# A change to a kernel

A Trainium2 kernel in raw Bass. Each change is traced through the code before it is run; then its result is given, and at the end why.

## The inputs

From the reference program:

~~~python
kernel_name = 'mk_early_fusion_embed_d1_tok_img256_r4_a2ace6'
~~~

The reference program's inputs, by name, type and shape:

~~~text
x: float32 [8, 64, 64, 64]
x_txt: int32 [8, 128]
L0_tok_Wq: float32 [64, 64]
L0_tok_bq: float32 [64]
L0_tok_Wk: float32 [64, 64]
L0_tok_bk: float32 [64]
L0_tok_Wv: float32 [64, 64]
L0_tok_bv: float32 [64]
L0_tok_Wo: float32 [64, 64]
L0_tok_bo: float32 [64]
L0_txt_shared_embedding: float32 [12504, 64]
L0_txt_hash_weights_table: float32 [25000, 2]
L0_attn_Wf: float32 [64, 512]
L0_attn_Uf: float32 [128, 512]
L0_attn_bf: float32 [512]
L0_attn_Wb: float32 [64, 512]
L0_attn_Ub: float32 [128, 512]
L0_attn_bb: float32 [512]
L0_attn_Wd: float32 [256, 512]
L0_attn_Ud: float32 [128, 512]
L0_attn_bd: float32 [512]
L0_attn_Wo: float32 [128, 64]
L0_attn_bo: float32 [64]
L0_ffn_attention_mask: float32 [8, 1, 1, 1024]
L0_ffn_wr: float32 [64, 1]
L0_ffn_br: float32 [1]
L0_ffn_w1: float32 [64, 256]
L0_ffn_b1: float32 [256]
L0_ffn_w2: float32 [256, 64]
L0_ffn_b2: float32 [64]
~~~

## The kernel

This version passes the check below. Parts that the changes do not touch are left out, as marked.

~~~python
from contextlib import ExitStack
import concourse.bass as bass
from concourse import mybir
F32 = mybir.dt.float32
F16 = mybir.dt.float16
BF16 = mybir.dt.bfloat16
I32 = mybir.dt.int32
ALU = mybir.AluOpType
ACT = mybir.ActivationFunctionType
AX = mybir.AxisListType
B, D, W = 8, 64, 64
GS, NH = 8, 8
T_IMG, T_TXT = (W // GS) ** 2, 128
T = T_IMG + T_TXT
HID = 128
PAIRS = B // 2
STRIPS = W // GS
SC = GS * B
TOK = T * B
CH_T = 16
CC = CH_T * B
CHUNKS = T // CH_T
TXT_CHUNKS = T_TXT // CH_T
IMG_CHUNKS = T_IMG // CH_T
HALF = T // 2
KEEP = max(1, int(0.5 * T)) - 1
EPS = 1e-5
HASH_P, HASH_M, HASH_IC = 100003, 12500, 4
HASH_A = (12345, 20011)
HASH_B = (6789, 54321)
VOCAB = 25000
# ... lines 32 to 37 stand in the diff
NEG = -30000.0
ROOT_MAGIC = float(0x5f3759df)
GELU_C, GELU_S = 0.044715, 0.7978845608028654
PA = {}
_at = 0
# ... lines 43 to 49 stand in the diff
PA_FIRST = PA["Uf"][0]
# ... lines 51 to 57 stand in the diff
def build(nc, x, ids, table, hashw, packa, packb, out):
    with ExitStack() as ctx:
        def sb(name, shape, dt=F32):
            return ctx.enter_context(nc.sbuf_tensor(name, shape, dt))
        def psum(name):
            return ctx.enter_context(nc.psum_tensor(name, [128, 512], F32))
        def sem(name):
            return ctx.enter_context(nc.semaphore(name))
        ca = sb("ca", [128, PA_N])
        cb = sb("cb", [65, PB_N])
        def A(name, rows=128):
            return ca[0:rows, PA[name][0]:PA[name][1]]
        def Bc(name, rows=D):
            return cb[0:rows, PB[name][0]:PB[name][1]]
# ... lines 72 to 98 left out
        hidx = sb("hidx", [128, 2 * B], I32)
        widx = sb("widx", [128, B], I32)
        emb = sb("emb", [128, 2, B, D])
# ... lines 102 to 127 stand in the diff
        sq = sb("sq", [D, CC])
        cen = sb("cen", [D, CC])
        var, var_nh, rstd, rt, ru, three_half = [sb(n, [128, 1]) for n in ("var", "var_nh", "rstd", "rt", "ru", "three_half")]
# ... lines 131 to 147 left out
        zA, zB, p_small, p_a, p_b, p_x0, p_x1, p_t = [psum(n) for n in (
            "zA", "zB", "p_small", "p_a", "p_b", "p_x0", "p_x1", "p_t")]
        p_x = [p_x0, p_x1]
# ... lines 151 to 183 stand in the diff
            return wcol[:, 8 * j:8 * j + 8].rearrange("p (o b) -> p o b", o=1).broadcast_to([HALF, n, B])
        def tb(ap):
# ... lines 186 to 196 left out
        def _(sp):
# ... lines 198 to 211 left out
            store(sp, 0)
            store(sp, 2)
# ... lines 214 to 229 stand in the diff
                done[0] += 1
                ins.then_inc(S["hash"], 1)
                pool.wait_ge(S["hash"], done[0])
# ... lines 233 to 259 left out
            pool.tensor_copy(hidx[:, :], hp[:, :]).then_inc(S["hidx"], 1)
            pool.tensor_scalar(widx[:, :], idf[:, :], float(VOCAB - 1), None, ALU.min).then_inc(S["hidx"], 1)
# ... lines 262 to 272 left out
            wd = [0]
            def w_(ins):
                wd[0] += 1
                ins.then_inc(S["weights"], 1)
            def settle():
                pool.wait_ge(S["weights"], wd[0])
            def g_block(ap, n):
                return ap.rearrange("p (n c) -> p n c", n=n)[:, :, 0:128]
            pool.wait_ge(s_cl, 16)
            pool.wait_ge(s_cb, 16)
# ... lines 283 to 291 stand in the diff
            w_(pool.tensor_scalar(A("Wo"), A("Wo"), 1.0 / H_SCALE, None, ALU.mult))
# ... lines 293 to 310 stand in the diff
                pool.tensor_tensor(emb[:, k, :, :], emb[:, k, :, :],
                                   hwt[:, :, k:k + 1].broadcast_to([128, B, D]), ALU.mult).then_inc(S["txt"], 1)
            pool.wait_ge(S["txt"], 2)
            pool.tensor_tensor(txt[:, :, :], emb[:, 0, :, :], emb[:, 1, :, :], ALU.add).then_inc(S["txt"], 1)
            def each(ap):
                return ap[:, :].rearrange("p (b o) -> p b o", o=1).broadcast_to([128, B, D])
            pool.wait_ge(S["tsum"], 1)
            pool.tensor_scalar(tmean[:, :], tmean[:, :], 1.0 / D, None, ALU.mult).then_inc(S["tmean"], 1)
            pool.wait_ge(S["tmean"], 1)
            pool.tensor_tensor(txtn[:, :, :], txt[:, :, :], each(tmean), ALU.subtract).then_inc(S["tcen"], 1)
            pool.wait_ge(S["tcen"], 1)
            pool.tensor_tensor(txt_sq[:, :, :], txtn[:, :, :], txtn[:, :, :], ALU.mult).then_inc(S["tsq"], 1)
            pool.wait_ge(S["tseed"], 1)
            for r in range(3):
                for m, (o, a, b, op) in enumerate(((tr1, troot, troot, ALU.mult), (tr2, tr1, tv_nh, ALU.mult),
# ... lines 326 to 332 stand in the diff
            def newton(k):
                pool.wait_ge(S["vseed"], k + 1)
# ... lines 335 to 343 left out
            pool.tensor_tensor(tb(tie[1]), tb(equal[1]), earlier(0, HALF), ALU.mult).then_inc(S["pool_beats"], 1)
        @block.tensor
# ... lines 346 to 358 stand in the diff
                if not first:
                    pe.wait_ge(xt_copied[e], (3 - 2 * e) * m)
# ... lines 361 to 364 left out
            def query(m):
                pe.wait_ge(S["qsum"], m + 1)
                mm(p_small[:, 0:32], A("wq"), qsum[:, bass.ds(m * 32, 32)]).then_inc(S["qp_mm"], 1)
# ... lines 368 to 398 left out
            def context(n):
                pe.wait_ge(S["y"], n + 1)
# ... lines 401 to 406 stand in the diff
                last.then_inc(S["o_mm"], 1)
            def strips(n, u, first):
# ... lines 409 to 433 left out
            pe.wait_ge(S["h1"], STRIPS - 2)
            context(STRIPS - 2)
            pe.wait_ge(xt_copied[0], 3 * STRIPS)
            pe.wait_ge(xt_copied[1], STRIPS)
            pe.wait_ge(S["txt"], 3)
            for b in range(B):
                last = pe.transpose(p_x[b // 4][0:D, (b % 4) * 128:(b % 4) * 128 + 128], txt[:, b, :], A("ident"))
# ... lines 441 to 449 stand in the diff
                    last = mm(p_t[:, k * CC:k * CC + CC], rcol[:, k:k + 1].broadcast_to([128, 128]), A("ident"))
                last.then_inc(S["bc_mm"], 1)
            probs_out(STRIPS - 1)
            pe.wait_ge(s_cb, 16)
            pe.wait_ge(S["h1"], 2 * EARLY)
            centre(0, EARLY)
            attn_out(STRIPS - 2)
            pixel_sums(STRIPS - 1, 1, None)
            pe.wait_ge(S["sq"], 1)
            variances(0, EARLY)
# ... lines 460 to 551 stand in the diff
            def mlp(u, k):
                if u == 1:
                    mm(p_t[0:D, 0:CC], A("Wo"), hist[:, :]).then_inc(S["f_mm"], 1)
                elif u == 2:
                    pe.wait_ge(S["h2"], k + 1)
                    mm(p_small[:, 0:CC], Bc("center"), h2[:, :]).then_inc(S["fcen"], 1)
                elif u == 3:
                    pe.wait_ge(S["fsq"], k + 1)
                    mm(p_a[:, 0:1], sq[:, :], Bc("mean")[:, 0:1]).then_inc(S["fvar"], 1)
# ... lines 561 to 567 left out
                elif u == 9:
                    mm(p_a[:, 256:256 + CC], Bc("wr", 65), xn[:, :]).then_inc(S["r_mm"], 1)
# ... lines 570 to 572 left out
                elif u == 12:
                    mm(p_x1[:, 0:CC], A("w2b"), ug[:, 128:256], start=False).then_inc(S["y2_mm"], 1)
                elif u == 13:
                    pe.wait_ge(S["bt"], k + 1)
                    pe.wait_ge(S["at"], k + 1)
# ... lines 578 to 589 stand in the diff
                for b in range(B):
                    last = pe.transpose(p_t[0:HALF, 256 + 8 * hf + b:256 + 8 * hf + b + 1], rivals[:, hf, :, b],
                                        A("ident", 1)[:, 0:1])
                last.then_inc(S["wc_mm"], 1)
            dec_body(0, False)
# ... lines 595 to 601 stand in the diff
                    rival_weights(1)
            pe.wait_ge(S["ab"], CHUNKS)
# ... lines 604 to 611 left out
        def _(act):
# ... lines 613 to 634 left out
            def sums(n):
                act.wait_ge(S["y_mm"], n + 1)
                act.wait_ge(S["rsum"], n + 1)
                for j in range(4):
                    last = act.activation(yrow[:, j * 128:j * 128 + 128], zA[:, j * 128:j * 128 + 128], ACT.Copy,
                                          scale=rsum[:, j:j + 1])
# ... lines 641 to 669 left out
            def squares(q, c0, c1):
                act.wait_ge(S["cen"], q)
# ... lines 672 to 678 stand in the diff
            act.copy(tcols[:, 4:8, :], p_x1[0:D, :].rearrange("d (b t) -> d b t", b=4)).then_inc(S["tt_copy"], 1)
# ... lines 680 to 724 stand in the diff
                    act.activation(sq[:, :], p_small[0:D, 0:CC], ACT.Square).then_inc(S["fsq"], 1)
                    act.copy(cen[:, :], p_small[0:D, 0:CC]).then_inc(S["cenc"], 1)
                elif u == 7:
                    act.wait_ge(S["u_mm"], 2 * k + 2)
                    act.activation(usq[:, :], p_b[:, 0:256], ACT.Square).then_inc(S["usq"], 1)
                elif u == 8:
                    act.wait_ge(S["r_mm"], k + 1)
                    act.copy(wrow[:, bass.ds(k * CC, CC)], p_a[:, 256:256 + CC]).then_inc(S["wrow"], 1)
                elif u == 9:
                    act.wait_ge(S["uin2"], k + 1)
                    act.activation(uth[:, :], uin2[:, :], ACT.Tanh, scale=GELU_S).then_inc(S["uth"], 1)
                elif u == 12:
                    act.wait_ge(S["ab_mm"], k + 1)
# ... lines 738 to 744 stand in the diff
            with act.Fori(1, CHUNKS) as k:
                dec_body(k, True)
            for u in range(CH_T):
                mlp(u, CHUNKS - 1)
            store(act, 1)
# ... lines 750 to 758 stand in the diff
                for p in range(PAIRS):
                    last = v.tensor_reduce(qsum[:, bass.ds(m * 32 + p * GS, GS)],
# ... lines 761 to 792 left out
            def tokens(n, o=zB):
                v.wait_ge(S["o_mm"], n + 1)
                v.tensor_scalar(h1T[:, bass.ds(n * SC, SC)].rearrange("d (g p e) -> d e p g", p=PAIRS, e=2),
                                o[0:D, 0:64].rearrange("d (e p g) -> d e p g", e=2, p=PAIRS),
                                Bc("bo"), None, ALU.add).then_inc(S["h1"], 1)
# ... lines 798 to 812 left out
            v.tensor_scalar(A("wq"), A("wq"), 1.0 / (GS * GS), None, ALU.mult).then_inc(S["wq"], 1)
# ... lines 814 to 827 left out
                v.tensor_reduce(tvar[:, :], txt_sq[:, :, :], AX.X, ALU.add).then_inc(S["tvar"], 1)
                v.wait_ge(S["tvar"], 1)
                v.tensor_scalar(tvar[:, :], tvar[:, :], 1.0 / D, EPS, ALU.mult, ALU.add).then_inc(S["tvar"], 1)
# ... lines 831 to 837 left out
            v.wait_ge(S["txt"], 3)
            v.tensor_reduce(tmean[:, :], txt[:, :, :], AX.X, ALU.add).then_inc(S["tsum"], 1)
            strips(STRIPS - 2, 0, 0, True, text_variances)
            v.wait_ge(S["tt_mm"], 1)
            v.tensor_copy(tcols[:, 0:4, :], p_x0[0:D, :].rearrange("d (b t) -> d b t", b=4)).then_inc(S["tt_copy"], 1)
            rd = [0]
            def r_(ins):
                rd[0] += 1
# ... lines 846 to 856 stand in the diff
                r_(v.tensor_scalar(rcol[:, c].bitcast(I32), rtmp[:, c].bitcast(I32), -1.0, ROOT_MAGIC, ALU.mult, ALU.add))
                root()
            def root_better(c0, c1):
# ... lines 860 to 864 left out
                r_(v.scalar_tensor_tensor(rcol[:, c], rtmp[:, c], 1.5, rcol[:, c], ALU.add, ALU.mult))
                root()
# ... lines 867 to 919 stand in the diff
            enc_body(CHUNKS - 1, False)
            v.wait_ge(S["lat"], 1)
            v.scalar_tensor_tensor(zc[:, :].rearrange("p (g b) -> p g b", g=4), p_t[:, 0:32].rearrange("p (g b) -> p g b", g=4),
# ... lines 923 to 931 stand in the diff
            v.tensor_tensor(zcs[1][:, :], zc[:, :], zcs[0][:, :], ALU.subtract).then_inc(S["zcs"], 1)
            def mlp(u, k):
                if u == 0:
                    v.wait_ge(S["f_mm"], k + 1)
                    v.scalar_tensor_tensor(h2[:, :], p_t[0:D, 0:CC], Bc("boA"), h1T[:, bass.ds(k * CC, CC)], ALU.add,
                                           ALU.add).then_inc(S["h2"], 1)
# ... lines 938 to 953 left out
                    v.tensor_tensor(parts[0:D, :], h2[:, :], xn[0:D, :], ALU.add).then_inc(S["at"], 1)
# ... lines 955 to 957 left out
                elif u == 8:
                    v.wait_ge(S["uin"], k + 1)
                    v.tensor_tensor(uin2[:, :], uin[:, :], p_b[:, 0:256], ALU.mult).then_inc(S["uin2"], 1)
                elif u == 9:
                    v.wait_ge(S["uth"], k + 1)
                    v.scalar_tensor_tensor(ug[:, :], uth[:, :], 1.0, p_b[:, 0:256], ALU.add, ALU.mult).then_inc(S["ug"], 1)
                elif u == 11:
                    v.wait_ge(S["y2_mm"], k + 1)
                    v.wait_ge(S["wrow"], k + 1)
                    v.scalar_tensor_tensor(parts[D:128, :], p_x1[D:128, 0:CC], A("b2")[D:128, :],
# ... lines 968 to 978 stand in the diff
                v.wait_ge(S["wc_mm"], hf + 1)
                v.tensor_copy(wcol[:, 8 * hf:8 * hf + 8], p_t[0:HALF, 256 + 8 * hf:256 + 8 * hf + 8]).then_inc(S["wcol"], 1)
# ... lines 981 to 1021 left out
def kernel(**inputs):
# ... lines 1023 to 1026 left out
    inp = {k: np.asarray(v) for k, v in inputs.items()}
    pa, pb = np.zeros((128, PA_N), f), np.zeros((65, PB_N), f)
    def put(name, val):
        val = np.asarray(val, f)
        pa[:val.shape[0], PA[name][0]:PA[name][1]] = val
    def putb(name, val):
        val = np.asarray(val, f)
        pb[:val.shape[0], PB[name][0]:PB[name][1]] = val
# ... lines 1035 to 1039 left out
    def gates(m):
        m = m.reshape(m.shape[0], 4, HID)
        return np.concatenate([m[:, k] for k in (2, 1, 0, 3)], axis=1)
# ... lines 1043 to 1063 left out
    wd = gates(inp["L0_attn_Wd"])
# ... lines 1065 to 1071 left out
    putb("center", np.tile(np.eye(D) - 1.0 / D, 2))
    putb("mean", np.full((D, 128), 1.0 / D))
# ... lines 1074 to 1081 stand in the diff
        "x": np.ascontiguousarray(inp["x"]),
        "ids": np.ascontiguousarray(inp["x_txt"].T),
# ... lines 1084 to 1094 left out
~~~

## The check

Each version is built for the chip and then run in the instruction-level simulator with its race detector on. The run must end, and the outputs must be finite and agree with the reference within bounds. A version can fail by a data race, a semaphore race, a deadlock, NaN or inf, wrong values, a read of memory that it has not written, or a refusal by the build. The simulator fills memory that was never written with NaN and refuses most reads of bytes that still belong to an earlier tile.

## Change 1, to the kernel above

~~~diff
--- before.py
+++ after.py
@@ -32,6 +32,8 @@
 DIGIT = 128
 H_SCALE = 2.0 ** 15
 U_SCALE = 2.0 ** 4
+X_SCALE = 2.0 ** 12
+W_SCALE = H_SCALE * U_SCALE / X_SCALE
 SEED_SCALE = 2.0 ** 5
 SEED_IDENT = H_SCALE * U_SCALE / SEED_SCALE
 Z_ACT = 0.5 / (H_SCALE * U_SCALE)
@@ -43,7 +45,8 @@
 for _name, _n in (("ident", 128), ("wq", 128), ("wk", 128), ("wv", 128), ("wo0", D), ("wo1", D), ("res0", D), ("res1", D),
                   ("headmask", 16), ("groupmask", 512), ("bq", 1), ("bv", 1),
                   ("Uf", 512), ("Ub", 512), ("Ud", 512), ("Wd0", 512), ("Wd1", 512), ("bd", 4),
-                  ("Wo", D), ("w2a", 128), ("w2b", 128), ("b2", 1), ("before", HALF)):
+                  ("Wo", D), ("w2a", 128), ("w2b", 128), ("b2", 1), ("before", HALF),
+                  ("Wx2", 1024), ("Wxb", 1024)):
     PA[_name] = (_at, _at + _n)
     _at += _n
 PA_N = _at
@@ -51,7 +54,7 @@
 PB = {}
 _at = 0
 for _name, _n in (("center", 128), ("mean", 128), ("bo", 1), ("boA", 1),
-                  ("Wf", 512), ("Wb", 512), ("w1", 256), ("wr", 128)):
+                  ("w1", 256), ("wr", 128)):
     PB[_name] = (_at, _at + _n)
     _at += _n
 PB_N = _at
@@ -102,26 +105,30 @@
         hwt = sb("hwt", [128, B, 2])
         txt = sb("txt", [128, B, D])
         sqT = sb("sqT", [D, T_IMG * B])
-        spread = sb("spread", [D, T_IMG * B])
+        spread = sb("spread", [128, T_IMG * B])
+        xs = sb("xs", [128, T_IMG * B])
         vcol, vhalf, rcol, rtmp = [sb(n, [128, IMG_CHUNKS]) for n in ("vcol", "vhalf", "rcol", "rtmp")]
         txtn = sb("txtn", [128, B, D])
+        txt2 = sb("txt2", [128, B, 2, D])
         txt_sq = sb("txt_sq", [128, B, D])
         tmean, tvar, tv_nh, troot, tr1, tr2, t_three = [sb(n, [128, B]) for n in (
             "tmean", "tvar", "tv_nh", "troot", "tr1", "tr2", "t_three")]
-        xnT = sb("xnT", [65, TOK])
-        seeds = [sb(f"seeds{p}", [128, 2 * CH_T * 32], F16) for p in range(2)]
+        XK = sb("XK", [128, TOK], F16)
+        XC = sb("XC", [128, TOK], F16)
+        WK = sb("WK", [128, 2 * 512], F16)
+        WC = sb("WC", [128, 2 * 512], F16)
         ident16 = sb("ident16", [128, 128], F16)
         Ua = sb("Ua", [128, 3 * 512], F16)
         Ul = sb("Ul", [128, 3 * 512], F16)
         Wda = sb("Wda", [128, 2 * 512], F16)
         Wdl = sb("Wdl", [128, 2 * 512], F16)
-        G = sb("G", [128, 2, 5, 16])
-        prod = sb("prod", [128, 2, 16])
-        osc = sb("osc", [128, 16])
-        tc = sb("tc", [128, 16])
-        H = sb("H", [128, 16])
-        ha = sb("ha", [128, 16], F16)
-        hb = sb("hb", [128, 16], F16)
+        G = [sb(f"G{d}", [128, 2, 5, B]) for d in range(2)]
+        prod = [sb(f"prod{d}", [128, 2, B]) for d in range(2)]
+        osc = [sb(f"osc{d}", [128, B]) for d in range(2)]
+        tc = [sb(f"tc{d}", [128, B]) for d in range(2)]
+        H = [sb(f"H{d}", [128, B]) for d in range(2)]
+        ha = [sb(f"ha{d}", [128, B], F16) for d in range(2)]
+        hb = [sb(f"hb{d}", [128, B], F16) for d in range(2)]
         zc = sb("zc", [128, 32])
         zcs = [sb(f"zcs{p}", [128, 32], F16) for p in range(2)]
         hist = sb("hist", [128, CC])
@@ -151,33 +158,29 @@
         s_ca, s_cl, s_cb, s_ids = sem("s_ca"), sem("s_cl"), sem("s_cb"), sem("s_ids")
         s_x = [sem("s_x0"), sem("s_x1")]
         xt_copied = [sem("xt_copied0"), sem("xt_copied1")]
-        proj = [sem("proj_f"), sem("proj_b")]
+        L = {n: [sem(f"s_{n}{d}") for d in range(2)] for n in (
+            "zgfi zo gates ogate prod cell osc tanhc ha hfull hb".split())}
         S = {n: sem("s_" + n) for n in (
             "xr qsum qp_mm qp qm qk_mm qk score_mm score negmax exp rsum xt_mm pt_mm pt y_mm yrow yt_mm y c_mm cmask ctxv ctxb "
-            "o_mm h1 wq cen sq var root bc_mm xnT seed_a seed_b hash hidx gath txt tt_mm tt_copy weights memset "
-            "tsum tmean tcen tsq tvar tseed tnewton txtn tn_mm tn_copy spread zgfi zgfi_back zo gates ogate prod cell osc tanhc ha hfull hb first_h wd lat zc zcs "
+            "o_mm h1 wq cen sq var root bc_mm xs xk_img x_img xk_txt xc_txt x_txt hash hidx gath txt tt_mm tt_copy weights memset "
+            "tsum tmean tcen tsq tvar tseed tnewton txtn tn_mm spread first_h wd lat zc zcs "
             "f_mm h2 fcen fsq cenc fvar varp vseed newton fbc xn "
             "r_mm wrow u_mm usq uin uin2 uth ug y2_mm bt at ab_mm ab wc_mm wcol equal beats pool_beats rank keep fin out"
         ).split()}
         block = ctx.enter_context(nc.Block())
         x_dram = x.rearrange("(p two) c (g w) h -> g (two c) p (w h)", two=2, w=GS)
-        WEIGHTS = 18
+        WEIGHTS = 23
         ROOTS = 13
         EARLY = IMG_CHUNKS - 1
         xt_bank, XT_ORDER = (p_x0, p_x1, p_a, zA), (2, 0, 1, 3)
-        tncols = xnT[0:D, T_IMG * B:TOK].rearrange("d (t b) -> d b t", b=B)
+        def xcols(tile, rows, j):
+            return tile[rows, T_IMG * B:TOK].rearrange("d (t b) -> d b t", b=B)[:, 4 * j:4 * j + 4, :]
+        def tn_bank(rows, j):
+            return p_x[j][rows, :].rearrange("d (b t) -> d b t", b=4)
+        UP, DOWN = slice(0, D), slice(D, 128)
         tcols = h1T[:, T_IMG * B:TOK].rearrange("d (t b) -> d b t", b=B)
         z_bank = (zA, p_a)
-        def seed_at(d, u):
-            return (d * CH_T + (u if d == 0 else CH_T - 1 - u)) * 32
-        def half_tokens(h, d):
-            return (h if d == 0 else 1 - h) * CH_T // 2
-        def seed_half(part, h, d):
-            at_ = (d * CH_T + half_tokens(h, d)) * 32
-            return seeds[part][:, at_:at_ + CH_T // 2 * 32].rearrange("p (t g b) -> p g t b", g=4, b=B)
-        def proj_half(h, d):
-            t0 = half_tokens(h, d)
-            return p_x[d][:, :].rearrange("p (g t b) -> p g t b", g=4, b=B)[:, :, t0:t0 + CH_T // 2, :]
+        o_bank = (zB, p_small)
         def own(i):
             return wrow[0:HALF, i * HALF * B:(i + 1) * HALF * B].rearrange("p (t b) -> p t b", b=B)
         def rival(j, n):
@@ -214,16 +217,17 @@
             sp.wait_ge(S["out"], 16 * CHUNKS // STORE_CHUNKS)
         @block.gpsimd
         def _(pool):
-            pool.memset(G[:, :, 0:4, :], 0.0).then_inc(S["gates"], 1)
-            pool.memset(G[:, :, 4, :], 0.0).then_inc(S["ogate"], 1)
-            pool.memset(ha[:, :], 0.0).then_inc(S["ha"], 1)
-            pool.memset(hb[:, :], 0.0).then_inc(S["hb"], 1)
+            for d in range(2):
+                pool.memset(G[d][:, :, 0:4, :], 0.0).then_inc(L["gates"][d], 1)
+                pool.memset(G[d][:, :, 4, :], 0.0).then_inc(L["ogate"][d], 1)
+                pool.memset(ha[d][:, :], 0.0).then_inc(L["ha"][d], 1)
+                pool.memset(hb[d][:, :], 0.0).then_inc(L["hb"][d], 1)
             pool.memset(three_half[:, :], 1.5).then_inc(S["memset"], 1)
             pool.memset(t_three[:, :], 1.5).then_inc(S["memset"], 1)
             pool.memset(ones16[:, :], 1.0).then_inc(S["memset"], 1)
             pool.wait_ge(S["memset"], 3)
             pool.memset(xn[64:65, :], 1.0).then_inc(S["memset"], 1)
-            pool.memset(xnT[64:65, :], 1.0).then_inc(S["memset"], 1)
+            pool.memset(XC[DOWN, :], X_SCALE).then_inc(S["memset"], 1)
             pool.wait_ge(S["memset"], 5)
             done = [0]
             def h_(ins):
@@ -283,9 +287,10 @@
             pool.wait_ge(s_ca, 16)
             Uall = ca[:, PA["Uf"][0]:PA["Ud"][1]]
             Wdall = ca[:, PA["Wd0"][0]:PA["Wd1"][1]]
-            Win = cb[:, PB["Wf"][0]:PB["Wb"][1]]
+            Wx2, Wxb = A("Wx2"), A("Wxb")
             w2all = ca[:, PA["w2a"][0]:PA["w2b"][1]]
-            w_(pool.tensor_scalar(Win, Win, SEED_SCALE, None, ALU.mult))
+            w_(pool.tensor_scalar(Wx2, Wx2, W_SCALE, None, ALU.mult))
+            w_(pool.tensor_scalar(Wxb, Wxb, W_SCALE, None, ALU.mult))
             w_(pool.tensor_scalar(Uall, Uall, U_SCALE, None, ALU.mult))
             w_(pool.tensor_scalar(Wdall, Wdall, U_SCALE, None, ALU.mult))
             w_(pool.tensor_scalar(A("bd"), A("bd"), SEED_SCALE, None, ALU.mult))
@@ -293,18 +298,22 @@
             w_(pool.tensor_scalar(w2all, w2all, 0.5, None, ALU.mult))
             w_(pool.tensor_scalar(ident16[:, :], A("ident"), SEED_IDENT, None, ALU.mult))
             settle()
-            w_(pool.tensor_scalar(g_block(Win, 2), g_block(Win, 2), 2.0, None, ALU.mult))
+            w_(pool.tensor_scalar(g_block(Wx2, 2), g_block(Wx2, 2), 2.0, None, ALU.mult))
+            w_(pool.tensor_scalar(g_block(Wxb, 2), g_block(Wxb, 2), 2.0, None, ALU.mult))
             w_(pool.tensor_scalar(g_block(Uall, 3), g_block(Uall, 3), 2.0, None, ALU.mult))
             w_(pool.tensor_scalar(g_block(Wdall, 2), g_block(Wdall, 2), 2.0, None, ALU.mult))
             w_(pool.tensor_scalar(A("bd")[:, 0:1], A("bd")[:, 0:1], 2.0, None, ALU.mult))
             settle()
+            w_(pool.tensor_copy(WK[:, :], Wx2))
+            w_(pool.tensor_copy(WC[:, :], Wxb))
             for m in range(3):
                 w_(pool.tensor_copy(Ua[:, m * 512:m * 512 + 512], Uall[:, m * 512:m * 512 + 512]))
             settle()
+            w_(pool.tensor_tensor(WC[UP, :], Wxb[UP, :], WC[UP, :], ALU.subtract))
+            w_(pool.tensor_tensor(WC[96:128, :], Wxb[96:128, :], WC[96:128, :], ALU.subtract))
             for m in range(3):
                 c = slice(m * 512, m * 512 + 512)
                 w_(pool.tensor_tensor(Ul[:, c], Uall[:, c], Ua[:, c], ALU.subtract))
-            w_(pool.tensor_copy(zcs[0][:, 0:2], A("bd")[:, 0:2]))
             assert wd[0] == WEIGHTS
             pool.wait_ge(S["gath"], 24 * 16)
             for k in range(2):
@@ -326,7 +335,8 @@
                                                    (tr1, tr2, t_three, ALU.add), (troot, tr1, troot, ALU.mult))):
                     pool.tensor_tensor(o[:, :], a[:, :], b[:, :], op).then_inc(S["tnewton"], 1)
                     pool.wait_ge(S["tnewton"], 4 * r + m + 1)
-            pool.tensor_tensor(txtn[:, :, :], txtn[:, :, :], each(troot), ALU.mult).then_inc(S["txtn"], 1)
+            for i in range(2):
+                pool.tensor_tensor(txt2[:, :, i, :], txtn[:, :, :], each(troot), ALU.mult).then_inc(S["txtn"], 1)
             pool.tensor_copy(Wda[:, :], Wdall).then_inc(S["wd"], 1)
             pool.wait_ge(S["wd"], 1)
             pool.tensor_tensor(Wdl[:, :], Wdall, Wda[:, :], ALU.subtract).then_inc(S["wd"], 1)
@@ -346,13 +356,6 @@
         def _(pe):
             def mm(o, l, r, start=True, stop=True):
                 return pe.matmul(o, l, r, start=start, stop=stop, skip_group_check=True)
-            def project(c, d, gates, ahead=False):
-                cols = c * CC if d == 0 else (CHUNKS - 1) * CC - c * CC
-                for g in gates:
-                    last = mm(p_x[d][:, g * CC:g * CC + CC], Bc("Wf" if d == 0 else "Wb", 65)[:, g * 128:g * 128 + 128],
-                              xnT[:, bass.ds(cols, CC)])
-                if gates[-1] == 3:
-                    last.then_inc(proj[d], 1)
             def pixels_out(m, s, e, first=False):
                 if e == 0:
                     pe.wait_ge(S["xr"], m + 1)
@@ -401,6 +404,8 @@
                 mm(zB[:, :], A("wv"), ysb[:, :]).then_inc(S["c_mm"], 1)
             def attn_out(n, o=zB):
                 pe.wait_ge(S["ctxb"], n + 1)
+                if o is p_t:
+                    pe.wait_ge(S["spread"], 1)
                 for e in range(2):
                     mm(o[0:D, 32 * e:32 * e + 32], A(f"wo{e}"), ctxb[:, :], start=(e == 0), stop=False)
                     last = mm(o[0:D, 32 * e:32 * e + 32], A(f"res{e}"), qsum[:, bass.ds(n * 32, 32)], start=False)
@@ -441,9 +446,9 @@
             last.then_inc(S["tt_mm"], 1)
             def centre(c0, c1):
                 mm(p_b[:, c0 * CC:c1 * CC], Bc("center"), h1T[:, c0 * CC:c1 * CC]).then_inc(S["cen"], 1)
-            def variances(c0, c1):
+            def variances(c0, c1, o=p_small):
                 for k in range(c0, c1):
-                    last = mm(p_small[:, k:k + 1], sqT[:, k * CC:k * CC + CC], Bc("mean")[:, 0:1])
+                    last = mm(o[:, k:k + 1], sqT[:, k * CC:k * CC + CC], Bc("mean")[:, 0:1])
                 last.then_inc(S["var"], 1)
             def spread_roots(c0, c1):
                 for k in range(c0, c1):
@@ -460,92 +465,90 @@
             sums_out(STRIPS - 1)
             pe.wait_ge(S["h1"], STRIPS - 1)
             context(STRIPS - 1)
-            pe.wait_ge(S["txtn"], 1)
+            pe.wait_ge(S["txtn"], 2)
             pe.wait_ge(S["tt_copy"], 2)
             for b in range(B):
-                last = pe.transpose(p_x[b // 4][0:D, (b % 4) * 128:(b % 4) * 128 + 128], txtn[:, b, :], A("ident"))
+                last = pe.transpose(p_x[b // 4][:, (b % 4) * 128:(b % 4) * 128 + 128],
+                                    txt2[:, b, :, :].rearrange("p i d -> p (i d)"), A("ident"))
             last.then_inc(S["tn_mm"], 1)
             pe.wait_ge(S["root"], ROOTS)
             spread_roots(0, EARLY)
-            pe.wait_ge(S["weights"], WEIGHTS)
-            pe.wait_ge(S["memset"], 5)
-            pe.wait_ge(S["tn_copy"], 2)
-            project(0, 1, range(4))
-            pe.wait_ge(S["xnT"], 1)
-            project(0, 0, range(4))
             def last_chunk(u):
                 if u == 1:
-                    attn_out(STRIPS - 1, p_small)
+                    attn_out(STRIPS - 1, p_t)
                 elif u == 3:
                     pe.wait_ge(S["h1"], STRIPS)
                     centre(EARLY, IMG_CHUNKS)
                 elif u == 5:
                     pe.wait_ge(S["sq"], 2)
-                    variances(EARLY, IMG_CHUNKS)
+                    variances(EARLY, IMG_CHUNKS, p_t)
                 elif u == 13:
                     pe.wait_ge(S["root"], 2 * ROOTS)
                     spread_roots(EARLY, IMG_CHUNKS)
             def U(part, net, g):
                 return part[:, net * 512 + g * 128:net * 512 + g * 128 + 128]
-            def z_gfi(d):
-                return z_bank[d][:, 0:3 * B].rearrange("p (g b) -> p g b", g=3)
-            def z_o(d):
-                return zB[:, 8 * d:8 * d + 8]
-            def seed(rows, dirs, t):
-                pe.wait_ge(S["gates"], t + 1)
+            def z(g, d):
+                return o_bank[d][:, 0:B] if g == 3 else z_bank[d][:, g * B:g * B + B]
+            def seed(rows, t):
+                pe.wait_ge(L["gates"][0], t + 1)
                 for part in range(2):
-                    for d in range(dirs):
-                        mm(z_gfi(d), ident16[:, :], rows(part, d)[:, 0:24], start=(part == 0))
-                pe.wait_ge(S["ogate"], t + 1)
+                    mm(zA[:, 0:24], ident16[:, :], rows(part)[:, 0:24], start=(part == 0))
+                pe.wait_ge(L["ogate"][0], t + 1)
                 for part in range(2):
-                    for d in range(dirs):
-                        mm(z_o(d), ident16[:, :], rows(part, d)[:, 24:32], start=(part == 0 and d == 0))
-            def recur(nets, t):
-                z = lambda g, d: z_o(d) if g == 3 else z_gfi(d)[:, g, :]
-                def high(gs):
-                    for d, net in enumerate(nets):
-                        for g in gs:
-                            for part in (Ua, Ul):
-                                mm(z(g, d), U(part, net, g), ha[:, 8 * d:8 * d + 8], start=False)
-                def low(gs, d):
-                    for g in gs:
-                        last = mm(z(g, d), U(Ua, nets[d], g), hb[:, 8 * d:8 * d + 8], start=False)
-                    return last
-                pe.wait_ge(S["ha"], t + 1)
-                high(range(3))
-                if len(nets) == 1:
-                    high([3])
-                pe.wait_ge(S["hb"], t + 1)
-                low(range(3), 0).then_inc(S["zgfi"], 1)
-                if len(nets) == 2:
-                    low(range(3), 1).then_inc(S["zgfi_back"], 1)
-                    high([3])
-                    low([3], 0)
-                low([3], len(nets) - 1).then_inc(S["zo"], 1)
+                    mm(zB[:, 0:B], ident16[:, :], rows(part)[:, 24:32], start=(part == 0))
+            def inputs(d, t):
+                token = t if d == 0 else -t + (T - 1)
+                cols = bass.ds(token * B, B)
+                pe.wait_ge(L["gates"][d], t + 1)
+                for g in range(4):
+                    if g == 3:
+                        pe.wait_ge(L["ogate"][d], t + 1)
+                    w = slice(d * 512 + g * 128, d * 512 + g * 128 + 128)
+                    mm(z(g, d), WK[:, w], XK[:, cols], start=(g in (0, 3)))
+                    mm(z(g, d), WC[:, w], XC[:, cols], start=False)
+            def recur(d, net, t):
+                def high(g):
+                    for part in (Ua, Ul):
+                        mm(z(g, d), U(part, net, g), ha[d][:, :], start=False)
+                def low(g):
+                    return mm(z(g, d), U(Ua, net, g), hb[d][:, :], start=False)
+                pe.wait_ge(L["ha"][d], t + 1)
+                for g in range(4):
+                    high(g)
+                pe.wait_ge(L["hb"][d], t + 1)
+                for g in range(3):
+                    last = low(g)
+                last.then_inc(L["zgfi"][d], 1)
+                low(3).then_inc(L["zo"][d], 1)
             def enc_body(c, ahead, extra=None):
                 for u in range(CH_T):
-                    if u % 8 == 0:
-                        pe.wait_ge(S["seed_b"], 4 * c + (2 + u // 4))
-                    seed(lambda part, d: seeds[part][:, seed_at(d, u):seed_at(d, u) + 32], 2, c * CH_T + u)
-                    if ahead and 4 <= u < 12:
-                        if u == 4:
-                            pe.wait_ge(S["seed_b"], 4 * c + 3)
-                        project(c + 1, (u - 4) // 4, [u % 4])
+                    t = c * CH_T + u
+                    recur(0, 0, t)
+                    inputs(1, t)
                     if extra is not None:
                         extra(u)
-                    recur((0, 1), c * CH_T + u)
+                    recur(1, 1, t)
+                    if ahead or u < CH_T - 1:
+                        inputs(0, c * CH_T + (u + 1))
+            pe.wait_ge(S["weights"], WEIGHTS)
+            pe.wait_ge(S["memset"], 5)
+            pe.wait_ge(S["x_img"], 1)
+            inputs(0, 0)
+            pe.wait_ge(S["x_txt"], 2)
             enc_body(0, True, last_chunk)
-            pe.wait_ge(S["xnT"], 2)
+            pe.wait_ge(S["x_img"], 2)
             with pe.Fori(1, CHUNKS - 1) as c:
                 enc_body(c, True)
             enc_body(CHUNKS - 1, False)
-            pe.wait_ge(S["hb"], T + 1)
+            for d in range(2):
+                pe.wait_ge(L["ha"][d], T + 1)
+                pe.wait_ge(L["hb"][d], T + 1)
             pe.wait_ge(S["wd"], 2)
             for g in range(4):
                 for d in range(2):
-                    c, b = slice(d * 512 + g * 128, d * 512 + g * 128 + 128), slice(8 * d, 8 * d + 8)
+                    c = slice(d * 512 + g * 128, d * 512 + g * 128 + 128)
                     for part, state in ((Wda, ha), (Wdl, ha), (Wda, hb)):
-                        last = mm(p_t[:, 8 * g:8 * g + 8], part[:, c], state[:, b],
+                        last = mm(p_t[:, 8 * g:8 * g + 8], part[:, c], state[d][:, :],
                                   start=(g == 0 and d == 0 and part is Wda and state is ha))
             last.then_inc(S["lat"], 1)
             pe.wait_ge(S["zcs"], 2)
@@ -578,12 +581,12 @@
                     pe.transpose(p_x0[:, 0:CC], parts[:, :], A("ident")).then_inc(S["ab_mm"], 1)
             def dec_body(k, behind, extra={}):
                 for u in range(CH_T):
-                    seed(lambda part, d: zcs[part][:, :], 1, k * CH_T + (T + u))
+                    seed(lambda part: zcs[part][:, :], k * CH_T + (T + u))
                     if behind:
                         mlp(u, k - 1)
                     if u in extra:
                         extra[u]()
-                    recur((2,), k * CH_T + (T + u))
+                    recur(0, 2, k * CH_T + (T + u))
             rivals = wrow[0:1, :].rearrange("p (h t b) -> p h t b", h=2, b=B)
             def rival_weights(hf):
                 pe.wait_ge(S["wrow"], CHUNKS // 2 * (hf + 1))
@@ -595,7 +598,7 @@
             with pe.Fori(1, CHUNKS - 1) as k:
                 dec_body(k, True)
             dec_body(CHUNKS - 1, True, {4: lambda: rival_weights(0)})
-            pe.wait_ge(S["hb"], 2 * T + 1)
+            pe.wait_ge(L["hb"][0], 2 * T + 1)
             for u in range(CH_T):
                 mlp(u, CHUNKS - 1)
                 if u == 10:
@@ -672,7 +675,10 @@
                 act.activation(sqT[:, c0 * CC:c1 * CC], p_b[0:D, c0 * CC:c1 * CC], ACT.Square).then_inc(S["sq"], 1)
             def roots(q, c0, c1):
                 act.wait_ge(S["bc_mm"], q)
-                act.copy(spread[:, c0 * CC:c1 * CC], p_t[0:D, c0 * CC:c1 * CC]).then_inc(S["spread"], 1)
+                act.copy(spread[:, c0 * CC:c1 * CC], p_t[:, c0 * CC:c1 * CC]).then_inc(S["spread"], 1)
+            def image_high(q, c0, c1):
+                act.wait_ge(S["xs"], q)
+                act.copy(XK[:, c0 * CC:c1 * CC], xs[:, c0 * CC:c1 * CC]).then_inc(S["xk_img"], 1)
             probs(STRIPS - 1)
             squares(1, 0, EARLY)
             act.wait_ge(S["tt_mm"], 1)
@@ -680,45 +686,35 @@
             sums(STRIPS - 1)
             sums_by_token(STRIPS - 1)
             act.wait_ge(S["tn_mm"], 1)
-            act.copy(tncols[:, 4:8, :], p_x1[0:D, :].rearrange("d (b t) -> d b t", b=4)).then_inc(S["tn_copy"], 1)
+            act.activation(xcols(XK, slice(0, 128), 1), tn_bank(slice(0, 128), 1), ACT.Copy, scale=X_SCALE).then_inc(S["xk_txt"], 1)
             roots(1, 0, EARLY)
+            act.wait_ge(S["xc_txt"], 1)
+            act.activation(xcols(XK, slice(0, 128), 0), tn_bank(slice(0, 128), 0), ACT.Copy, scale=X_SCALE).then_inc(S["xk_txt"], 1)
+            image_high(1, 0, EARLY)
             def last_chunk(u):
                 if u == 3:
                     squares(2, EARLY, IMG_CHUNKS)
                 elif u == 13:
                     roots(2, EARLY, IMG_CHUNKS)
-            def seeds_high(c, h, d):
-                act.wait_ge(proj[d], c + 1)
-                act.copy(seed_half(0, h, d), proj_half(h, d)).then_inc(S["seed_a"], 1)
-            def step(t, par, nb):
-                def gates(d):
-                    return act.activation(G[:, par, 1:4, B * d:B * d + B],
-                                          z_bank[d][:, 0:3 * B].rearrange("p (g b) -> p g b", g=3), ACT.Tanh, scale=Z_ACT)
-                act.wait_ge(S["zgfi"], t + 1)
-                last = gates(0)
-                if nb == 2 * B:
-                    act.wait_ge(S["zgfi_back"], t + 1)
-                    last = gates(1)
-                last.then_inc(S["gates"], 1)
-                act.wait_ge(S["zo"], t + 1)
-                act.activation(G[:, par, 4, 0:nb], zB[:, 0:nb], ACT.Tanh, scale=Z_ACT).then_inc(S["ogate"], 1)
-                act.wait_ge(S["cell"], t + 1)
-                act.activation(tc[:, 0:nb], G[:, 1 - par, 0, 0:nb], ACT.Tanh, scale=0.5).then_inc(S["tanhc"], 1)
-            def enc_body(c, ahead, extra=None):
+                elif u == 14:
+                    image_high(2, EARLY, IMG_CHUNKS)
+            def step(d, t, par):
+                act.wait_ge(L["zgfi"][d], t + 1)
+                act.activation(G[d][:, par, 1:4, :], z_bank[d][:, 0:3 * B].rearrange("p (g b) -> p g b", g=3), ACT.Tanh,
+                               scale=Z_ACT).then_inc(L["gates"][d], 1)
+                act.wait_ge(L["zo"][d], t + 1)
+                act.activation(G[d][:, par, 4, :], o_bank[d][:, 0:B], ACT.Tanh, scale=Z_ACT).then_inc(L["ogate"][d], 1)
+                act.wait_ge(L["cell"][d], t + 1)
+                act.activation(tc[d][:, :], G[d][:, 1 - par, 0, :], ACT.Tanh, scale=0.5).then_inc(L["tanhc"][d], 1)
+            def enc_body(c, extra=None):
                 for u in range(CH_T):
-                    step(c * CH_T + u, u % 2, 2 * B)
+                    for d in range(2):
+                        step(d, c * CH_T + u, u % 2)
                     if extra is not None:
                         extra(u)
-                    if u in (0, 2):
-                        seeds_high(c, 1, u // 2)
-                    elif ahead and u in (9, 12):
-                        seeds_high(c + 1, 0, (u - 9) // 3)
-            for d in range(2):
-                seeds_high(0, 0, d)
-            enc_body(0, True, last_chunk)
-            with act.Fori(1, CHUNKS - 1) as c:
-                enc_body(c, True)
-            enc_body(CHUNKS - 1, False)
+            enc_body(0, last_chunk)
+            with act.Fori(1, CHUNKS) as c:
+                enc_body(c)
             def mlp(u, k):
                 if u == 1:
                     act.wait_ge(S["fcen"], k + 1)
@@ -738,7 +734,7 @@
                     act.copy(ab[:, bass.ds(k * 128, 128)], p_x0[:, 0:CC]).then_inc(S["ab"], 1)
             def dec_body(k, behind):
                 for u in range(CH_T):
-                    step(k * CH_T + (T + u), u % 2, B)
+                    step(0, k * CH_T + (T + u), u % 2)
                     if behind:
                         mlp(u, k - 1)
             dec_body(0, False)
@@ -750,9 +746,6 @@
             store(act, 3)
         @block.vector
         def _(v):
-            def seeds_low(c, h, d):
-                v.wait_ge(S["seed_a"], 4 * c + (2 * h + d + 1))
-                v.tensor_tensor(seed_half(1, h, d), proj_half(h, d), seed_half(0, h, d), ALU.subtract).then_inc(S["seed_b"], 1)
             hm_b = A("headmask").rearrange("p (o m) -> p o m", o=1).broadcast_to([128, 32, 16])
             def group_sums(m, s, loads):
                 v.wait_ge(s_x[s], 16 * loads)
@@ -846,11 +839,11 @@
                 ins.then_inc(S["root"], 1)
             def root():
                 v.wait_ge(S["root"], rd[0])
-            def root_guess(q, c0, c1):
+            def root_guess(q, c0, c1, o=p_small):
                 c = slice(c0, c1)
                 v.wait_ge(S["var"], q)
-                r_(v.tensor_scalar(vcol[:, c], p_small[:, c], EPS, None, ALU.add))
-                r_(v.tensor_scalar(vhalf[:, c], p_small[:, c], EPS, -0.5, ALU.add, ALU.mult))
+                r_(v.tensor_scalar(vcol[:, c], o[:, c], EPS, None, ALU.add))
+                r_(v.tensor_scalar(vhalf[:, c], o[:, c], EPS, -0.5, ALU.add, ALU.mult))
                 root()
                 r_(v.tensor_scalar(rtmp[:, c].bitcast(I32), vcol[:, c].bitcast(I32), 1, None, ALU.logical_shift_right))
                 root()
@@ -867,53 +860,85 @@
             def normalised(q, c0, c1):
                 c = slice(c0 * CC, c1 * CC)
                 v.wait_ge(S["spread"], q)
-                v.tensor_tensor(xnT[0:D, c], p_b[0:D, c], spread[:, c], ALU.mult).then_inc(S["xnT"], 1)
+                v.scalar_tensor_tensor(xs[:, c], p_b[:, c], X_SCALE, spread[:, c], ALU.mult, ALU.mult).then_inc(S["xs"], 1)
+            def image_low(q, c0, c1):
+                c = slice(c0 * CC, c1 * CC)
+                v.wait_ge(S["xs"], q)
+                v.tensor_copy(XC[UP, c], xs[UP, c])
+                v.wait_ge(S["xk_img"], q)
+                v.tensor_tensor(XK[DOWN, c], xs[DOWN, c], XK[DOWN, c], ALU.subtract).then_inc(S["x_img"], 1)
+            def text_copy(j):
+                if j == 1:
+                    v.wait_ge(S["xk_txt"], 1)
+                return v.tensor_scalar(xcols(XC, UP, j), tn_bank(UP, j), X_SCALE, None, ALU.mult)
+            def text_low(j):
+                v.wait_ge(S["xk_txt"], 2 - j)
+                v.scalar_tensor_tensor(xcols(XK, DOWN, j), tn_bank(DOWN, j), X_SCALE, xcols(XK, DOWN, j), ALU.mult,
+                                       ALU.subtract).then_inc(S["x_txt"], 1)
             root_guess(1, 0, EARLY)
             for _ in range(3):
                 root_better(0, EARLY)
             assert rd[0] == ROOTS
             context_own(STRIPS - 1)
             v.wait_ge(S["tn_mm"], 1)
-            v.tensor_copy(tncols[:, 0:4, :], p_x0[0:D, :].rearrange("d (b t) -> d b t", b=4)).then_inc(S["tn_copy"], 1)
+            text_copy(0).then_inc(S["xc_txt"], 1)
             normalised(1, 0, EARLY)
+            text_copy(1)
+            text_low(1)
+            image_low(1, 0, EARLY)
+            text_low(0)
             context(STRIPS - 1)
             def last_chunk(u):
                 if u == 1:
-                    tokens(STRIPS - 1, p_small)
+                    tokens(STRIPS - 1, p_t)
                 elif u == 5:
-                    root_guess(2, EARLY, IMG_CHUNKS)
+                    root_guess(2, EARLY, IMG_CHUNKS, p_t)
                 elif u in (6, 7, 8):
                     root_better(EARLY, IMG_CHUNKS)
                 elif u == 14:
                     normalised(2, EARLY, IMG_CHUNKS)
-            def step(t, par, nb, h_out):
-                v.wait_ge(S["gates"], t + 2)
-                v.scalar_tensor_tensor(prod[:, :, 0:nb], G[:, par, 2:4, 0:nb], 1.0, G[:, par, 0:2, 0:nb], ALU.add,
-                                       ALU.mult).then_inc(S["prod"], 1)
-                v.wait_ge(S["prod"], t + 1)
-                v.scalar_tensor_tensor(G[:, 1 - par, 0, 0:nb], prod[:, 0, 0:nb], 0.5, prod[:, 1, 0:nb], ALU.mult,
-                                       ALU.add).then_inc(S["cell"], 1)
-                v.wait_ge(S["ogate"], t + 2)
-                v.tensor_scalar(osc[:, 0:nb], G[:, par, 4, 0:nb], 1.0, 0.5 * H_SCALE, ALU.add,
-                                ALU.mult).then_inc(S["osc"], 1)
-                v.wait_ge(S["tanhc"], t + 1)
-                v.wait_ge(S["osc"], t + 1)
-                v.tensor_tensor(ha[:, 0:nb], osc[:, 0:nb], tc[:, 0:nb], ALU.mult).then_inc(S["ha"], 1)
-                v.tensor_tensor(h_out, osc[:, 0:nb], tc[:, 0:nb], ALU.mult).then_inc(S["hfull"], 1)
-                v.wait_ge(S["hfull"], t + 1)
-                v.tensor_tensor(hb[:, 0:nb], h_out, ha[:, 0:nb], ALU.subtract).then_inc(S["hb"], 1)
+                elif u == 15:
+                    image_low(2, EARLY, IMG_CHUNKS)
+            def products(d, t, par):
+                v.wait_ge(L["gates"][d], t + 2)
+                v.scalar_tensor_tensor(prod[d][:, :, :], G[d][:, par, 2:4, :], 1.0, G[d][:, par, 0:2, :], ALU.add,
+                                       ALU.mult).then_inc(L["prod"][d], 1)
+            def cell(d, t, par):
+                v.wait_ge(L["prod"][d], t + 1)
+                v.scalar_tensor_tensor(G[d][:, 1 - par, 0, :], prod[d][:, 0, :], 0.5, prod[d][:, 1, :], ALU.mult,
+                                       ALU.add).then_inc(L["cell"][d], 1)
+            def scaled_o(d, t, par):
+                v.wait_ge(L["ogate"][d], t + 2)
+                v.tensor_scalar(osc[d][:, :], G[d][:, par, 4, :], 1.0, 0.5 * H_SCALE, ALU.add,
+                                ALU.mult).then_inc(L["osc"][d], 1)
+            def state_high(d, t, h_out):
+                v.wait_ge(L["tanhc"][d], t + 1)
+                v.wait_ge(L["osc"][d], t + 1)
+                v.tensor_tensor(ha[d][:, :], osc[d][:, :], tc[d][:, :], ALU.mult).then_inc(L["ha"][d], 1)
+                v.tensor_tensor(h_out, osc[d][:, :], tc[d][:, :], ALU.mult).then_inc(L["hfull"][d], 1)
+            def state_low(d, t, h_out):
+                v.wait_ge(L["hfull"][d], t + 1)
+                v.tensor_tensor(hb[d][:, :], h_out, ha[d][:, :], ALU.subtract).then_inc(L["hb"][d], 1)
             def enc_body(c, ahead, extra=None):
                 for u in range(CH_T):
-                    step(c * CH_T + u, u % 2, 2 * B, H[:, :])
+                    t, par = c * CH_T + u, u % 2
+                    state_high(0, t, H[0][:, :])
+                    products(1, t, par)
+                    state_low(0, t, H[0][:, :])
+                    cell(1, t, par)
+                    scaled_o(1, t, par)
                     if extra is not None:
                         extra(u)
-                    if u in (1, 3):
-                        seeds_low(c, 1, u // 2)
-                    elif ahead and u in (10, 13):
-                        seeds_low(c + 1, 0, (u - 10) // 3)
-            v.wait_ge(S["memset"], 5)
-            for d in range(2):
-                seeds_low(0, 0, d)
+                    state_high(1, t, H[1][:, :])
+                    if ahead or u < CH_T - 1:
+                        products(0, c * CH_T + (u + 1), 1 - par)
+                    state_low(1, t, H[1][:, :])
+                    if ahead or u < CH_T - 1:
+                        cell(0, c * CH_T + (u + 1), 1 - par)
+                        scaled_o(0, c * CH_T + (u + 1), 1 - par)
+            products(0, 0, 0)
+            cell(0, 0, 0)
+            scaled_o(0, 0, 0)
             enc_body(0, True, last_chunk)
             with v.Fori(1, CHUNKS - 1) as c:
                 enc_body(c, True)
@@ -923,9 +948,9 @@
                                    SEED_SCALE / (H_SCALE * U_SCALE),
                                    A("bd").rearrange("p (g o) -> p g o", o=1).broadcast_to([128, 4, B]), ALU.mult,
                                    ALU.add).then_inc(S["zc"], 1)
-            v.memset(G[:, 0, 0, :], 0.0).then_inc(S["zc"], 1)
-            v.memset(ha[:, :], 0.0).then_inc(S["zc"], 1)
-            v.memset(hb[:, :], 0.0).then_inc(S["zc"], 1)
+            v.memset(G[0][:, 0, 0, :], 0.0).then_inc(S["zc"], 1)
+            v.memset(ha[0][:, :], 0.0).then_inc(S["zc"], 1)
+            v.memset(hb[0][:, :], 0.0).then_inc(S["zc"], 1)
             v.wait_ge(S["zc"], 4)
             v.tensor_copy(zcs[0][:, :], zc[:, :]).then_inc(S["zcs"], 1)
             v.wait_ge(S["zcs"], 1)
@@ -968,11 +993,16 @@
                                            wrow[D:128, bass.ds(k * CC, CC)], ALU.add, ALU.mult).then_inc(S["bt"], 1)
             def dec_body(k, behind, extra=None):
                 for u in range(CH_T):
-                    step(k * CH_T + (T + u), u % 2, B, H[:, 0:B] if u == 0 else hist[:, u * B:u * B + B])
+                    t, h_out = k * CH_T + (T + u), H[0][:, :] if u == 0 else hist[:, u * B:u * B + B]
+                    products(0, t, u % 2)
+                    cell(0, t, u % 2)
+                    scaled_o(0, t, u % 2)
+                    state_high(0, t, h_out)
+                    state_low(0, t, h_out)
                     if behind:
                         mlp(u, k - 1)
                     if u == 1:
-                        v.tensor_copy(hist[:, 0:B], H[:, 0:B]).then_inc(S["first_h"], 1)
+                        v.tensor_copy(hist[:, 0:B], H[0][:, :]).then_inc(S["first_h"], 1)
                     if extra is not None:
                         extra(u)
             def rival_columns(hf):
@@ -1074,8 +1104,11 @@
     putb("bo", inp["L0_tok_bo"][:, None])
     putb("boA", inp["L0_attn_bo"][:, None])
     put("b2", twice(inp["L0_ffn_b2"]))
-    for n, b in (("Wf", "bf"), ("Wb", "bb")):
-        putb(n, gates(np.concatenate([inp["L0_attn_" + n], inp["L0_attn_" + b][None]])))
+    wx = np.concatenate([gates(inp["L0_attn_" + n]) for n in ("Wf", "Wb")], axis=1)
+    bx = np.concatenate([gates(inp["L0_attn_" + n][None]) for n in ("bf", "bb")], axis=1)
+    none = np.zeros((31, 2 * 512), f)
+    put("Wx2", np.concatenate([wx, wx]))
+    put("Wxb", np.concatenate([wx, bx, none, bx, none]))
     putb("w1", np.concatenate([inp["L0_ffn_w1"], inp["L0_ffn_b1"][None]]))
     putb("wr", np.repeat(np.concatenate([inp["L0_ffn_wr"], inp["L0_ffn_br"][None]]), 128, axis=1))
     arrays = {
~~~

### Trace

1. Hunks in order.
 - Constants: `X_SCALE` and `W_SCALE`. `Wx2` and `Wxb` join `ca`; `Wf` and `Wb` leave `cb`.
 - Tiles: `xnT` and `seeds` are replaced by `XK`, `XC`, `WK`, `WC`, `xs` and `txt2`. `G/prod/osc/tc/H/ha/hb` become one tile per direction.
 - Semaphores: `L[...]` per direction, new `x_img/x_txt/xk_*/xc_txt/xs`, `WEIGHTS = 23`, and `o_bank = (zB, p_small)`.
 - Pool: per-direction memsets, `XC[DOWN]`, weight splits, and two `txtn` writes.
 - PE: `project` goes, `inputs` arrives. The last strip's attention output and variance move to `p_t`.
 - ACT and Vector: `image_high/low`, `text_copy/low`, and per-direction steps interleaved.
 - Decoder and host packing follow the new names.

2. Weight count. The first group has 8 operations (Wx2, Wxb, Uall, Wdall, bd, Wo, w2all, ident16). The second has 5, making 13. The copies are 2+3, making 18, and the subtractions 2+3, making 23. This agrees with the assert.

3. Scales. `W_SCALE` is 2^19/2^12 = 2^7, and X times W gives 2^19 = H_SCALE·U_SCALE, which `Z_ACT` undoes. A normalised value over 64 features is at most about 7.9, so 7.9·4096 is about 32500, below the fp16 maximum.
 - `Wxb` has 64+1+31+1+31 = 128 rows.
 - WC row 64 keeps fp16(bias), and row 96 gets the remainder from `WC[96:128, :]`. The zero rows meet the 4096 rows harmlessly.
 - `XK` UP is high x and DOWN is low x, both against high w. `XC` UP is x against low w. The omitted product, low x by low w, is tiny.

4. Are rows 64..127 of the sources written? `center` is `np.tile(..., 2)`, 64x128, so `p_b` gets 128 rows. `spread_roots` uses a 128-wide broadcast stationary operand, so `p_t` gets 128 rows. `txt2[:, b, :, :]` is 128 columns, so the transposes fill all rows of `p_x`. `XC[DOWN]` is memset and PE waits `memset` 5. Every source row has a writer.

5. Prologue of ACT against Vector. Vector does `text_copy(0)` on p_x0 UP while ACT copies p_x1: different banks. ACT waits `xc_txt` 1 before reading p_x0. Vector waits `xk_txt` 1 before reading p_x1 and `xk_txt` 2 before `text_low(0)`. `image_low(1)` waits `xk_img` 1, which ACT gives after `xs` 1, already issued by Vector. No cycle and no shared bank at one time.

6. Two writes lack an increment: `v.tensor_copy(XC[UP, c], xs[UP, c])` and `text_copy(1)`. Each is followed on the same Vector queue by a write that increments `x_img` or `x_txt`. The Trainium skill states VectorE is strict FIFO and drains between operations, so the later completion covers the earlier write. PE waits on those later values.

7. Columns read by PE. `x_img` 1 covers tokens 0..47. Chunk 0 reads forward tokens 0..16 (16 from the ahead call) and backward tokens 191..176. `x_txt` 2 precedes the first backward read. `x_img` 2 is waited before chunk 1, so tokens 48..63 are ready. At t = 100 the backward token is 91, and at t = 191 it is 0: in range. The second `image_low` writes columns 384..511 only, which chunk 0 does not touch.

8. First z write. `inputs(0, 0)` writes zA and zB after `x_img` 1, yet Vector's `context(STRIPS - 1)` comes later than `x_img`; the old `seed_b` wait came after it. Does that call still read zB? `context_own(STRIPS - 1)` stands before the text copies and is therefore ordered. The semaphore names `cmask`, then `ctxv`, `ctxb` suggest the zB read sits in the own part, but both bodies are left out. The printed lines show no late read of zB.

9. Accumulation bits. In `inputs`, g=0 starts zA or p_a, and g=1,2 without start find cleared bits and overwrite. WC then adds. g=3 starts its own bank. The Trainium skill's PSUM page gives that behaviour. Re-entry waits `gates[d] >= t+1` and `ogate[d] >= t+1`: t=0 met by the memset, t=1 by ACT's first reads, t=191 by those of t=190.

10. Moved banks. `attn_out(..., p_t)` waits `spread` 1, so ACT has left p_t. Vector `tokens` reads p_t and raises `h1`. PE waits h1, centres, waits `sq` 2, then writes p_t column 3. `spread_roots` writes 384..511 after `root` 26, which follows Vector's reads. p_small's early variances are consumed before `root` 13, which PE waits before the first `inputs(1, 0)`. These close.

11. Steady recurrence. Vector at t does state 0, products/cell/scaled_o 1, state 1, then products/cell/scaled_o 0 for t+1. ACT does step(0,t), step(1,t). `state_high(0,t)` needs `cell(0,t)`, issued one trip before. PE `recur(0,0,t+1)` needs ha[0], hb[0] = t+2, given in trip t. Nothing waits on its own successor.
 - tc is rewritten after `cell(d,t+1)`, which follows both readers of tc.
 - ha is rewritten after zgfi, which follows all `high` matmuls.
 - hb is rewritten after osc, ogate and zo, so `low(3)` is finished.

12. Extras in chunk 0. u=13: PE spreads, ACT copies after its steps. u=14: Vector normalises on `spread` 2 before state 1, ACT's `image_high` waits `xs` 2. u=15: Vector waits `xk_img` 2, and ACT gave it before step(0,15). Vector's end-of-14 `products(0, 15)` needs only the first activation of ACT step(0,15), which waits, through PE, only on work Vector already issued. No deadlock.

13. Initial increments. Each L semaphore with a memset goes from 0 to 1 through Pool, and PE waits 1 on gates, ogate, ha and hb before ACT or Vector can add. No semaphore ambiguity. At the end PE waits ha and hb = 193 for both directions before `lat`. Decoder u=0 has par 0, matching the memset of `G[0][:, 0, 0, :]`.

14. SBUF growth: ca +8 KiB, cb -4, XK/XC +6, xnT -6, seeds -4, WK/WC +4, xs +2, txt2 +4, about +10 KiB. ca is about 25 KiB of some 208, so growth is modest. The negated register expression `-t + (T - 1)` is not contradicted by any printed line.

15. No fault follows from the printed lines. The riskiest new access is `inputs(0, 0)` writing zB ahead of `context(STRIPS - 1)`, closed by `context_own` preceding `x_img` as far as is printed. The forecast is a pass.

Verdict before the run: it passes the check (chance of passing: 77 in 100).

### Result

The version failed with a data race.

~~~text
RaceCondition: Serialization hazard (Pool instruction with Q7 core 6 reading SBUF partitions 96-111 then Pool instruction with Q7 core 0 reading SBUF partitions 96-111): the earlier instruction completes at semaphore $169 >= 384 and engine Pool has only waited for $169 >= 0 when the current instruction issues; two Q7 cores both reading, or both writing, the same 16 SBUF partitions at the same time can corrupt data and hang the Pool engine (seen on trn2 hardware). Make the Pool engine wait for the earlier instruction's completion before it issues the current one.
Earlier instruction:
I-266 :  PL DMACopy out=[dt.float32@hwt_set+14:[[16, 128], [1, 2]]] in=[dt.float32@hashw_set:[[2, 25000], [1, 2]], dt.int32@widx_set+7:[[8, 128], [1, 1]], R[Pool_last_index_264]] queue=qPoolDynamic mode=Copy oob_is_err=True cce_op=AluOpType.bypass single_packet=False ant_dge_precooked=False  update:S[s_gath]+=16
Current instruction:
I-292 :  PL TensorTensor out=[dt.float16@WC_set+98304:[[1024, 32], [1, 1024]]] in=[dt.float32@ca_set+612695:[[6327, 32], [1, 1024]], dt.float16@WC_set+98304:[[1024, 32], [1, 1024]]] op=AluOpType.subtract  update:S[s_weights]++1
~~~

## Trying a fix

The message pairs a gather DMA (I-266), which adds 16 to `s_gath` and is complete at 384, with the WC subtraction I-292. Its 32 rows and 1024 columns are `WC[96:128, :]`, a line the change adds. Cores are counted from the start partition, so core 0 reads 96-111 there, while core 6 reads them for the DMA. Pool waits for `24 * 16` only later. Waiting earlier would not suffice: the next, full-height `Ul` subtraction puts core 6 on 96-111 with no wait after core 0. The repair must start at partition 0. Rows 64 and 96 both hold `bx`, and `XC[DOWN]` is constant, so one subtraction over `WC[0:96]` leaves the remainder in 64 and the high part in 96. The weight count becomes 8+5+5+4 = 22. The offset memsets of `xn` and `XC` already stand between waits.

~~~diff
--- before.py
+++ after.py
@@ -170,5 +170,5 @@
         block = ctx.enter_context(nc.Block())
         x_dram = x.rearrange("(p two) c (g w) h -> g (two c) p (w h)", two=2, w=GS)
-        WEIGHTS = 23
+        WEIGHTS = 22
         ROOTS = 13
         EARLY = IMG_CHUNKS - 1
@@ -310,6 +310,5 @@
                 w_(pool.tensor_copy(Ua[:, m * 512:m * 512 + 512], Uall[:, m * 512:m * 512 + 512]))
             settle()
-            w_(pool.tensor_tensor(WC[UP, :], Wxb[UP, :], WC[UP, :], ALU.subtract))
-            w_(pool.tensor_tensor(WC[96:128, :], Wxb[96:128, :], WC[96:128, :], ALU.subtract))
+            w_(pool.tensor_tensor(WC[0:96, :], Wxb[0:96, :], WC[0:96, :], ALU.subtract))
             for m in range(3):
                 c = slice(m * 512, m * 512 + 512)
~~~

Starting at partition 0 keeps each core on its own 16 partitions, as in the neighbouring full-height operations. Rows 65 to 95 are zero minus zero, and the two bias parts still sum to the same value. The count of 22 meets the assert and the PE wait. The main risk is a later fault hidden by this early stop, above all `inputs(0, 0)` writing zB before `context(STRIPS - 1)`, whose body is left out. Chance of passing: 77 in 100.

The patched version passed the check.

The run confirms the cure: starting at partition 0 leaves each Pool core on its own partitions, so the subtraction needs no added wait. The bias's high part and remainder trade rows 96 and 64; nothing of the change is given up. Starting at partition 0 was not the only repair, as the try's "must" has it: by the message's rule a wait for the gathers before the 32-row subtraction, together with a `settle()` after it, would also do. The passing run covers both hunks together, and the patched version was not run on a chip. The forecast's worry about zB rests on a left-out body, and no fault showed there.

## Why change 1 failed

The rule that decides the case comes from the message: two Pool instructions that both read, or both write, the same 16 partitions through different Q7 cores need a wait between them. The `settle()` calls do not supply it for the gathers, since they wait only on `S["weights"]`.

In the passing kernel the weight operations after the gathers start at partition 0, so each core meets only its own 16 partitions, and the late wait sufficed.

The hazard is real on trn2. The GPSIMD page of the Trainium skill says consecutive Pool instructions are no barrier between cores. The `Ul` pair has no wait at all; for the gather itself the intervening settled operations may already hold core 6 back. Neither was run on a chip.

The trace in hindsight. Step 2 is true but stopped short. Its count of copies and subtractions agrees with the assert, but a count says nothing about the order between Q7 cores. Step 3 even wrote "row 96 gets the remainder from `WC[96:128, :]`" but looked only at the values.

No step listed the neighbours of that added instruction on Pool, or applied Pool's lack of a barrier between cores. The start partition, the instructions behind it and the place of the `gath` wait were all printed; the lines that issue the gathers were left out, and that cores are counted from the start partition came with the message.

Step 6 leaned on a drain between Vector operations to cover an uncounted write. The VectorE page also says the DRAIN is no data-visibility fence, so only the in-order queue supports that claim. The patched version keeps those lines and passes, which settles nothing about a chip.

Step 15 is the false step: it said "No fault follows from the printed lines" and forecast a pass, though the printed lines show the offset subtraction and the `Ul` subtraction with no wait between them. It also named `inputs(0, 0)` on zB as the riskiest access, away from the fault. The counts in steps 2, 7, 13 and 14 hold on recounting.

To carry over. When a change adds a Pool instruction whose operand starts at a nonzero partition, count its Q7 cores from that start and check that Pool has waited for every earlier Pool instruction, indirect DMAs included, that, through another core, read partitions it reads or wrote partitions it writes, or that, through any core, used the same bytes with one of the two writing. Check the Pool instructions after it the same way, until Pool has waited for it.
